# A change to a kernel

A Trainium2 kernel in Tile for eight cores. Each change is traced through the code before it is run; then its result is given, and at the end why.

## The inputs

From the reference program:

~~~python
kernel_name = 'mk_conv_seq_d1_conv_nhwc128_f3ea0d'
~~~

The reference program's inputs, by name, type and shape, before any split over the cores:

~~~text
x: bfloat16 [2, 256, 128, 128]
L0_conv_ln_t_w: bfloat16 [128]
L0_conv_ln_t_b: bfloat16 [128]
L0_conv_t_wi: bfloat16 [384, 128]
L0_conv_t_bi: bfloat16 [384]
L0_conv_t_wo: bfloat16 [128, 128]
L0_conv_t_bo: bfloat16 [128]
L0_conv_ln_f_w: bfloat16 [128]
L0_conv_ln_f_b: bfloat16 [128]
L0_conv_f_wi: bfloat16 [384, 128]
L0_conv_f_bi: bfloat16 [384]
L0_conv_f_wo: bfloat16 [128, 128]
L0_conv_f_bo: bfloat16 [128]
L0_conv_ln_n_w: bfloat16 [128]
L0_conv_ln_n_b: bfloat16 [128]
L0_conv_w1: bfloat16 [512, 128]
L0_conv_b1: bfloat16 [512]
L0_conv_w2: bfloat16 [128, 512]
L0_conv_b2: bfloat16 [128]
~~~

## The kernel

This version passes the check below. Lines that stand in the diff are not repeated here, as marked.

~~~python
import numpy as np
import ml_dtypes
from concourse import mybir, bass
from concourse.libnrt import PhysicalAddress, get_fabric, logical_to_physical_core_id
BF = mybir.dt.bfloat16
F32 = mybir.dt.float32
ACT = mybir.ActivationFunctionType
ALU = mybir.AluOpType
EPS = 1e-5
SCALE = 1.0 / float(np.sqrt(32.0))
NEG = -30000.0
P = "L0_conv_"
def input_shard_spec():
    return {}
def peer(arm, rank):
    base = arm.logical - arm.logical % 8
    return PhysicalAddress.from_phys(logical_to_physical_core_id(base + rank, arm.node_id_4))
def mask_of(a, b):
    return get_fabric().get_dma_mask(a.rid, int(a.se_id), b.rid, int(b.se_id))
def kernel(tc, ins, outs):
    nc = tc.nc
    out = outs[0]
    x = ins["x"]
    PE, VE, SC, GP, SP = nc.tensor, nc.vector, nc.scalar, nc.gpsimd, nc.sync
    k = np.arange(128)
    causal = np.where(k[None, :] >= k[:, None], 0.0, NEG)
    fk = 4 * (k % 32) + k // 32
    band = np.where(np.abs(fk[None, :] - fk[:, None]) <= 16, 0.0, NEG)
    cst = np.concatenate([np.eye(128), causal, band], axis=1).astype(ml_dtypes.bfloat16)
    cst_d = nc.inline_tensor(cst)
    rd = nc.dram_tensor("rd", [2, 256, 128, 128], BF)
    import contextlib
    es = contextlib.ExitStack()
    with es:
# ... lines 35 to 60 stand in the diff
        def load(name, rows):
            n = rows // 128
            t = cp.tile([128, n, 128], BF, name="ld_" + name)
            SC.dma_start(out=t[:], in_=ins[P + name][:, :].rearrange("(n p) c -> p n c", p=128))
            return t
        def col(name, n):
            t = cp.tile([128, n], BF, name="col_" + name)
            SC.dma_start(out=t[:], in_=ins[P + name][:].rearrange("(n p) -> p n", p=128))
            return t
        wi_d = {"t": load("t_wi", 384)}
        lnw = {"t": col("ln_t_w", 1)}
        lnb = {"t": col("ln_t_b", 1)}
        bi = {"t": col("t_bi", 3)}
        wo_d = {"t": load("t_wo", 128)}
        wi_d["f"] = load("f_wi", 384)
        lnw["f"], lnb["f"], bi["f"] = col("ln_f_w", 1), col("ln_f_b", 1), col("f_bi", 3)
        wo_d["f"] = load("f_wo", 128)
        w1_d = load("w1", 512)
        lnw["n"], lnb["n"] = col("ln_n_w", 1), col("ln_n_b", 1)
        b1c = col("b1", 4)
        w2_d = cp.tile([128, 4, 128], BF, name="w2_d")
        SC.dma_start(out=w2_d[:], in_=ins[P + "w2"][:, :].rearrange("p (n c) -> p n c", n=4))
# ... lines 83 to 91 stand in the diff
        VE.memset(ones_row[:], 0.0)
        VE.memset(ones_row[0:1, :], 1.0)
        def wT(src, n, name, scale=None, keep=False):
            ps = psM.tile([128, n, 128], BF, tag="m", name="ps_" + name)
            for i in range(n):
                PE.transpose(ps[:, i], src[:, i], ident)
            raw = None
            if scale is None or keep:
                raw = cp.tile([128, n, 128], BF, name=name + "_raw")
                VE.tensor_copy(raw[:], ps[:])
            if scale is None:
                return raw, raw
            o = cp.tile([128, n, 128], BF, name=name)
            VE.tensor_scalar_mul(o[:], ps[:], scale)
            return raw, o
        def vec(lhs_list, rhs, add, name, dt=F32):
            n = len(lhs_list)
            ps = psM.tile([128, 512], F32, tag="m", name="psv_" + name)
            for i, l in enumerate(lhs_list):
                PE.matmul(ps[:, i:i + 1], lhsT=l, rhs=rhs, start=True, stop=True)
            o = cp.tile([128, n], dt, name=name)
            VE.tensor_tensor(o[:], ps[:, 0:n], add, ALU.add)
            return o
        def bias_row(lhs_col, wT_raw, bname, name):
            row = cp.tile([128, 128], BF, name=name + "_row")
            VE.memset(row[:], 0.0)
            SC.dma_start(out=row[0:1, :], in_=ins[P + bname][:].rearrange("(o c) -> o c", o=1))
            if lhs_col is not None:
                ps = psM.tile([128, 512], F32, tag="m", name="psr_" + name)
                PE.matmul(ps[0:1, 0:128], lhsT=lhs_col, rhs=wT_raw, start=True, stop=True)
                VE.tensor_tensor(row[0:1, :], ps[0:1, 0:128], row[0:1, :], ALU.add)
            rep = cp.tile([128, 4, 128], BF, name=name)
            VE.tensor_copy(rep[:], row[:].unsqueeze(1).to_broadcast([128, 4, 128]))
            return rep
        W = {}
        def prep(s):
            wraw, wT_ = wT(wi_d[s], 3, f"wi{s}", scale=lnw[s][:, 0:1], keep=True)
            _, woT = wT(wo_d[s], 1, f"wo{s}")
            bq = vec([wraw[:, 0]], lnb[s][:, 0:1], bi[s][:, 0:1], f"bq{s}")
            bv = vec([wraw[:, 2]], lnb[s][:, 0:1], bi[s][:, 2:3], f"bv{s}", BF)
# ... lines 132 to 353 stand in the diff
~~~

## The check

Each version is built for the chip and then run in the instruction-level simulator with its race detector on. The run must end, and the outputs must be finite and agree with the reference within bounds. A version can fail by a data race, a semaphore race, a deadlock, NaN or inf, wrong values, a read of memory that it has not written, or a refusal by the build. The simulator fills memory that was never written with NaN and refuses most reads of bytes that still belong to an earlier tile. Tile gives a tile its slot at its first write; tiles of one tag take their slots in the order in which the code first writes them, while other ready work may be reordered; a deadlock over slots is found when the kernel is built. The race detector takes semaphore waits and drains, with what follows from them, as order. Queue order serves between TensorE's matmuls and transposes, except in the row-tile case below; on another engine it does not order a compute instruction's write after an earlier compute instruction's read, whatever the distance. It also counts as data races, when nothing orders them, two engines on one PSUM bank and 32-partition quadrant, reads included; two matmuls from different row tiles of one tiling mode into one bank and quadrant; and two Pool instructions in which different Q7 cores both read or both write the same 16 partitions, the cores being counted from each operand's start partition. A wait on an engine's compute instruction covers its earlier compute instructions. Most reads of SBUF or PSUM bytes last written under another tensor's name are refused, padding included.

## Change 1, to the kernel above

~~~diff
--- before.py
+++ after.py
@@ -35,26 +35,27 @@
         pool = lambda name, bufs: es.enter_context(tc.sbuf_pool(name=name, bufs=bufs))
         cp = pool("cp", 1)
         big = pool("big", 1)
-        sm = pool("sm", 4)
+        sm = pool("sm", 6)
         xp = pool("xp", 3)
         qp = pool("qp", 3)
-        pp = pool("pp", 3)
-        hp = pool("hp", 2)
-        yp = pool("yp", 3)
+        pp = pool("pp", 10)
+        hp = pool("hp", 4)
+        mp = pool("mp", 2)
+        mt = pool("mt", 8)
+        mk = pool("mk", 6)
         psS = es.enter_context(tc.psum_pool(name="psS", bufs=2))
         psM = es.enter_context(tc.psum_pool(name="psM", bufs=4))
         xs = big.tile([128, 2, 2, 2048], BF, name="xs")
         xF = big.tile([128, 2, 8, 512], BF, name="xF")
         sb = [big.tile([128, 8, 512], BF, name=f"sb{b}") for b in range(2)]
         rb = [big.tile([128, 8, 512], BF, name=f"rb{b}") for b in range(2)]
-        x1 = [big.tile([128, 8, 512], BF, name=f"x1_{b}") for b in range(2)]
-        x2 = [big.tile([128, 8, 512], BF, name=f"x2_{b}") for b in range(2)]
         pid = nc.sync.partition_id()
         for b in range(2):
-            for h in range(2):
-                SP.dma_start(
-                    out=xs[:, b, h],
-                    in_=x[b, h * 128:(h + 1) * 128, bass.ds(pid * 16, 16), :].rearrange("t f c -> t (f c)"))
+            for u in range(2):
+                for h in range(2):
+                    SP.dma_start(
+                        out=xs[:, b, h, u * 1024:(u + 1) * 1024],
+                        in_=x[b, h * 128:(h + 1) * 128, bass.ds(pid * 16 + u * 8, 8), :].rearrange("t f c -> t (f c)"))
         cs = cp.tile([128, 384], BF, name="cs")
         SC.dma_start(out=cs[:], in_=cst_d[:, :])
         ident, causal_t, band_t = cs[:, 0:128], cs[:, 128:256], cs[:, 256:384]
@@ -83,9 +84,10 @@
         for b in range(2):
             SP.dma_start(
                 out=xF[:, b],
-                in_=x[b, bass.ds(pid * 32, 32), :, :].rearrange("(m t) (p j) c -> t p m (j c)", t=4, j=4)
-                .rearrange("t p m e -> (t p) m e") if False else
-                x[b, bass.ds(pid * 32, 32), :, :].rearrange("t f c -> (t f c)").rearrange("(m p e) -> p m e", p=128, e=512))
+                in_=x[b, bass.ds(pid * 32, 32), :, :].rearrange("t f c -> (t f c)").rearrange("(m p e) -> p m e", p=128, e=512))
+        def exp_ln_table():
+            SC.add_instruction(mybir.InstLoadActFuncSet(
+                name=nc.get_next_instruction_name(), act_func_set_id=6, ins=[], outs=[]))
         eps_t = cp.tile([128, 1], F32, name="eps_t")
         VE.memset(eps_t[:], EPS)
         ones_row = cp.tile([128, 128], BF, name="ones_row")
@@ -132,222 +134,381 @@
             bo = bias_row(bv[:], woT[:, 0], s + "_bo", f"bo{s}")
             W[s] = dict(wq=wT_[:, 0], wk=wT_[:, 1], wv=wT_[:, 2], wo=woT[:, 0], bq=bq, bo=bo)
         prep("t")
-        prep("f")
-        w1raw, w1T = wT(w1_d, 4, "w1", scale=lnw["n"][:, 0:1], keep=True)
-        _, w2T = wT(w2_d, 4, "w2")
-        b1v = vec([w1raw[:, i] for i in range(4)], lnb["n"][:, 0:1], b1c[:], "b1v")
-        b2r = bias_row(None, None, "b2", "b2r")
-        va = [cp.tile([128, 4, 4, 33], BF, name=f"va{i}") for i in range(3)]
+        def prep_mlp():
+            w1raw, W["w1T"] = wT(w1_d, 4, "w1", scale=lnw["n"][:, 0:1], keep=True)
+            _, W["w2T"] = wT(w2_d, 4, "w2")
+            W["b1v"] = vec([w1raw[:, i] for i in range(4)], lnb["n"][:, 0:1], b1c[:], "b1v")
+            W["b2r"] = bias_row(None, None, "b2", "b2r")
+        va = [cp.tile([128, 4, 4, 33], BF, name=f"va{i}") for i in range(4)]
         for t in va:
             VE.memset(t[:, :, :, 32:33], 1.0)
         va_i = [0]
-        def stats(aps):
-            n = len(aps)
-            st = sm.tile([128, 16, 6], F32, name="st")
+        def stats_raw(st, i0, aps):
             for i, a in enumerate(aps):
-                VE.bn_stats(st[:, i, :], a)
+                VE.bn_stats(st[:, i0 + i, :], a)
+        def fin_a(st, n):
             t1 = sm.tile([128, 16], F32, name="t1")
             t2 = sm.tile([128, 16], F32, name="t2")
-            rs = sm.tile([128, 16], F32, name="rs")
-            nm = sm.tile([128, 16], F32, name="nm")
             me, mo, ve, vo = st[:, :n, 1], st[:, :n, 4], st[:, :n, 2], st[:, :n, 5]
             VE.tensor_tensor(t1[:, :n], me, mo, ALU.subtract)
             VE.scalar_tensor_tensor(t1[:, :n], t1[:, :n], 32.0, t1[:, :n], ALU.mult, ALU.mult)
             VE.tensor_tensor(t2[:, :n], ve, vo, ALU.add)
             VE.tensor_tensor(t1[:, :n], t1[:, :n], t2[:, :n], ALU.add)
+            VE.tensor_tensor(t2[:, :n], me, mo, ALU.add)
+            return t1, t2
+        def fin_b(t1, n):
+            rs = mk.tile([128, 16], F32, name="rs")
             SC.activation(rs[:, :n], t1[:, :n], ACT.Ln, bias=eps_t[:, 0:1], scale=1.0 / 128)
             SC.activation(rs[:, :n], rs[:, :n], ACT.Exp, scale=-0.5)
-            VE.tensor_tensor(t2[:, :n], me, mo, ALU.add)
+            return rs
+        def fin_c(t2, rs, n):
+            nm = mk.tile([128, 16], F32, name="nm")
             VE.scalar_tensor_tensor(nm[:, :n], t2[:, :n], -0.5, rs[:, :n], ALU.mult, ALU.mult)
-            return rs, nm
-        def norm_T(aps, rs, nm, i0, eng, rows=False):
-            xh = xp.tile([128, 4, 128], BF, name="xh")
+            return nm
+        def fin(st, n):
+            t1, t2 = fin_a(st, n)
+            rs = fin_b(t1, n)
+            return rs, fin_c(t2, rs, n)
+        def norm(aps, rs, nm, i0, eng=GP, pl=xp):
+            xh = pl.tile([128, 4, 128], BF, name="xh")
             for i, a in enumerate(aps):
                 eng.tensor_scalar(xh[:, i], a, rs[:, i0 + i:i0 + i + 1], nm[:, i0 + i:i0 + i + 1], ALU.mult, ALU.add)
+            return xh
+        def transp(xh, rows=False, pl=xp):
             ps = psM.tile([128, 4, 128], BF, tag="m", name="xhT_ps")
             for i in range(4):
                 PE.transpose(ps[:, i], xh[:, i], ident)
-            xT = xp.tile([128, 4, 128], BF, name="xT")
+            xT = pl.tile([128, 4, 128], BF, name="xT")
             if rows:
-                VE.tensor_copy(xT[:].rearrange("p i (j a) -> p i j a", j=4), ps[:].rearrange("p j (i a) -> p i j a", i=4))
+                SC.copy(xT[:].rearrange("p i (j a) -> p i j a", j=4), ps[:].rearrange("p j (i a) -> p i j a", i=4))
             else:
                 VE.tensor_copy(xT[:], ps[:])
             return xT
-        def qkv(xT, w, vcols):
+        def mk_q(xT, w, on_act):
             q = qp.tile([128, 4, 128], BF, name="q")
-            kk = qp.tile([128, 4, 128], BF, name="k")
-            v = va[va_i[0] % 3]
-            va_i[0] += 1
             ps = psM.tile([128, 4, 128], F32, tag="m", name="q_ps")
             PE.matmul(ps[:], lhsT=w["wq"], rhs=xT[:], start=True, stop=True)
-            VE.tensor_scalar_add(q[:], ps[:], w["bq"][:, 0:1])
+            if on_act:
+                SC.activation(q[:], ps[:], ACT.Identity, bias=w["bq"][:, 0:1])
+            else:
+                VE.tensor_scalar_add(q[:], ps[:], w["bq"][:, 0:1])
+            return q
+        def mk_k(xT, w):
+            kk = qp.tile([128, 4, 128], BF, name="k")
             ps = psM.tile([128, 4, 128], F32, tag="m", name="k_ps")
             PE.matmul(ps[:], lhsT=w["wk"], rhs=xT[:], start=True, stop=True)
             SC.copy(kk[:], ps[:])
+            return kk
+        def mk_v(xT, w, on_act):
+            v = va[va_i[0] % 4]
+            va_i[0] += 1
             ps = psM.tile([128, 4, 128], F32, tag="m", name="v_ps")
             for i in range(4):
-                PE.matmul(ps[:, i], lhsT=vcols(i), rhs=w["wv"], start=True, stop=True)
-            VE.tensor_copy(v[:, :, :, 0:32], ps[:].rearrange("p i (h d) -> p i h d", h=4))
-            return q, kk, v
+                PE.matmul(ps[:, i], lhsT=xT[:, i], rhs=w["wv"], start=True, stop=True)
+            vs = ps[:].rearrange("p i (h d) -> p i h d", h=4)
+            if on_act:
+                SC.copy(v[:, :, :, 0:32], vs)
+            else:
+                VE.tensor_copy(v[:, :, :, 0:32], vs)
+            return v
         def onorm(o_ps, o_sb, n):
             r = sm.tile([128, 2, 4], F32, name="r")
             VE.reciprocal(r[:, :n], o_ps[:, :n, :, 32])
             VE.tensor_tensor(o_sb, o_ps[:, :n, :, 0:32], r[:, :n].unsqueeze(3).to_broadcast([128, n, 4, 32]), ALU.mult)
-        def t_pair(b, u, j, rs, nm):
-            fs = [8 * u + j, 8 * u + 4 + j]
-            aps = [xs[:, b, h, f * 128:(f + 1) * 128] for f in fs for h in range(2)]
-            i0 = 4 * j
-            xT = norm_T(aps, rs, nm, i0, GP)
-            w = W["t"]
-            q, kk, v = qkv(xT, w, lambda i: xT[:, i])
-            o_sb = xp.tile([128, 4, 4, 32], BF, name="o_sb")
-            for s in range(2):
-                pr = []
-                for hp_ in range(2):
-                    S = psS.tile([128, 2, 512], F32, tag="S", name="S")
-                    for hh in range(2):
-                        PE.matmul(S[:, hh, 0:384].rearrange("p (a c) -> p a c", c=128)[:, 0:3:2, :], lhsT=ident,
-                                  rhs=causal_t.unsqueeze(1).to_broadcast([128, 2, 128]), start=True, stop=True,
-                                  skip_group_check=True)
-                    for hh in range(2):
-                        h = 2 * hp_ + hh
-                        hs = slice(32 * h, 32 * h + 32)
-                        PE.matmul(S[:, hh, 0:256], lhsT=kk[hs, 2 * s], rhs=q[hs, 2 * s:2 * s + 2],
-                                  start=False, stop=True, skip_group_check=True)
-                        PE.matmul(S[:, hh, 256:384], lhsT=kk[hs, 2 * s + 1], rhs=q[hs, 2 * s + 1],
-                                  start=False, stop=True, skip_group_check=True)
-                    pt = pp.tile([128, 2, 384], BF, name="pt")
-                    SC.activation(pt[:], S[:, :, 0:384], ACT.Exp, scale=SCALE)
-                    pr.append(pt)
-                o_ps = psM.tile([128, 2, 4, 33], F32, tag="m", name="o_ps")
-                for qt in range(2):
-                    for h in range(4):
-                        pt = pr[h // 2]
-                        if qt == 0:
-                            PE.matmul(o_ps[:, 0, h], lhsT=pt[:, h % 2, 0:128], rhs=v[:, 2 * s, h], start=True, stop=True)
-                        else:
-                            PE.matmul(o_ps[:, 1, h], lhsT=pt[:, h % 2, 128:256], rhs=v[:, 2 * s, h], start=True, stop=False)
-                            PE.matmul(o_ps[:, 1, h], lhsT=pt[:, h % 2, 256:384], rhs=v[:, 2 * s + 1, h], start=False, stop=True)
-                onorm(o_ps, o_sb[:, 2 * s:2 * s + 2], 2)
+        def o_transp(o_sb):
             ps = psM.tile([128, 4, 128], BF, tag="m", name="oT_ps")
             for i in range(4):
                 PE.transpose(ps[:, i], o_sb[:, i].rearrange("p h d -> p (h d)"), ident)
-            pos = 4 * j + 2 * u
-            dst = sb[b][:].rearrange("p s (t f) -> p s t f", f=16)[:, :, :, pos:pos + 2]
-            src = ps[:].rearrange("p (q h) (s t) -> p h s t q", q=2, s=4)
-            for h in range(2):
-                VE.tensor_copy(dst[:, 4 * h:4 * h + 4], src[:, h])
-        def t_half(b):
-            for u in range(2):
-                order = [(f, h) for j in range(4) for f in (8 * u + j, 8 * u + 4 + j) for h in range(2)]
-                rs, nm = stats([xs[:, b, h, f * 128:(f + 1) * 128] for f, h in order])
+            return ps
+        class St:
+            pass
+        def t_tiles(u, j):
+            return [(f, h) for f in (8 * u + j, 8 * u + 4 + j) for h in range(2)]
+        tst = {}
+        def t_bn(b, u, j):
+            if j == 0:
+                tst[b, u] = mk.tile([128, 16, 6], F32, name="st")
+            stats_raw(tst[b, u], 4 * j, [xs[:, b, h, f * 128:(f + 1) * 128] for f, h in t_tiles(u, j)])
+        def t_item(b, u, j):
+            d = St()
+            w = W["t"]
+            def f_norm():
+                if (b, u) == (0, 0):
+                    st = mk.tile([128, 16, 6], F32, name="st")
+                    stats_raw(st, 0, [xs[:, b, h, f * 128:(f + 1) * 128] for f, h in t_tiles(u, j)])
+                    rs, nm = fin(st, 4)
+                    i0 = 0
+                else:
+                    rs, nm = tst[b, u]
+                    i0 = 4 * j
+                d.xh = norm([xs[:, b, h, f * 128:(f + 1) * 128] for f, h in t_tiles(u, j)], rs, nm, i0)
+            def f_next():
+                n = 2 * b + u + 1
+                if n < 4:
+                    t_bn(n // 2, n % 2, j)
+                    if j == 3:
+                        tst[n // 2, n % 2] = fin(tst[n // 2, n % 2], 16)
+            def f_T():
+                d.xT = transp(d.xh)
+            def f_q():
+                d.q = mk_q(d.xT, w, False)
+            def f_k():
+                d.k = mk_k(d.xT, w)
+            def f_v():
+                d.v = mk_v(d.xT, w, False)
+            d.pr = {}
+            def f_S(s):
+                def f():
+                    S = [psS.tile([128, 2, 512], F32, tag="S", name="S") for _ in range(2)]
+                    for hh in range(2):
+                        PE.matmul(S[1][:, hh, 0:384].rearrange("p (a c) -> p a c", c=128)[:, 0:3:2, :], lhsT=ident,
+                                  rhs=causal_t.unsqueeze(1).to_broadcast([128, 2, 128]), start=True, stop=True,
+                                  skip_group_check=True)
+                    for part in range(2):
+                        for hp_ in range(2):
+                            for hh in range(2):
+                                h = 2 * hp_ + hh
+                                hs = slice(32 * h, 32 * h + 32)
+                                if part == 0:
+                                    if hp_ == 0:
+                                        PE.matmul(S[hp_][:, hh, 0:256], lhsT=d.k[hs, 2 * s], rhs=d.q[hs, 2 * s:2 * s + 2],
+                                                  start=True, stop=True)
+                                    else:
+                                        PE.matmul(S[hp_][:, hh, 0:128], lhsT=d.k[hs, 2 * s], rhs=d.q[hs, 2 * s],
+                                                  start=False, stop=True, skip_group_check=True)
+                                        PE.matmul(S[hp_][:, hh, 128:256], lhsT=d.k[hs, 2 * s], rhs=d.q[hs, 2 * s + 1],
+                                                  start=True, stop=True, skip_group_check=True)
+                                else:
+                                    PE.matmul(S[hp_][:, hh, 256:384], lhsT=d.k[hs, 2 * s + 1], rhs=d.q[hs, 2 * s + 1],
+                                              start=hp_ == 0, stop=True, skip_group_check=True)
+                    for hp_ in range(2):
+                        pt = pp.tile([128, 2, 512], BF, tag="pt", name="pt")
+                        SC.activation(pt[:, :, 0:384], S[hp_][:, :, 0:384], ACT.Exp, scale=SCALE)
+                        if hp_ == 0:
+                            dg = pt[:, :, 0:384].rearrange("p g (a c) -> p g a c", c=128)[:, :, 0:3:2, :]
+                            GP.affine_select(out=dg, in_=dg, pattern=[[0, 2], [0, 2], [1, 128]], compare_op=ALU.is_ge,
+                                             fill=0.0, base=0, channel_multiplier=-1)
+                        d.pr[s, hp_] = pt
+                return f
+            def f_PV(s):
+                def f():
+                    if s == 0:
+                        d.o = xp.tile([128, 4, 4, 32], BF, name="o_sb")
+                    o_ps = psM.tile([128, 2, 4, 33], F32, tag="m", name="o_ps")
+                    for h in range(4):
+                        pt = d.pr[s, h // 2]
+                        PE.matmul(o_ps[:, 0, h], lhsT=pt[:, h % 2, 0:128], rhs=d.v[:, 2 * s, h], start=True, stop=True)
+                        PE.matmul(o_ps[:, 1, h], lhsT=pt[:, h % 2, 128:256], rhs=d.v[:, 2 * s, h], start=True, stop=False)
+                        PE.matmul(o_ps[:, 1, h], lhsT=pt[:, h % 2, 256:384], rhs=d.v[:, 2 * s + 1, h], start=False, stop=True)
+                    onorm(o_ps, d.o[:, 2 * s:2 * s + 2], 2)
+                return f
+            def f_oT():
+                ps = o_transp(d.o)
+                pos = 4 * j + 2 * u
+                dst = sb[b][:].rearrange("p s (t f) -> p s t f", f=16)[:, :, :, pos:pos + 2]
+                src = ps[:].rearrange("p (q h) (s t) -> p h s t q", q=2, s=4)
+                for h in range(2):
+                    VE.tensor_copy(dst[:, 4 * h:4 * h + 4], src[:, h])
+            ops = [(0, 0.5, f_norm), (0, 11, f_next), (1, 1, f_T), (2, 2, f_q), (2, 3, f_k), (2, 7, f_v),
+                   (3, 0, f_S(0)), (3, 6, f_S(1)), (4, 5, f_PV(0)), (4, 8, f_PV(1)), (5, 9, f_oT)]
+            if u == 1 and j == 3:
+                ops.append((5, 30, lambda: exchange(b)))
+            return ops
+        def f_item(b, m):
+            d = St()
+            w = W["f"]
+            xm = xF[:, b, m].rearrange("p (j c) -> p j c", j=4)
+            tiles = [xm[:, j] for j in range(4)]
+            def f_ro():
+                rv = rb[b][:].rearrange("p r (t j a) -> p j t r a", j=4, a=4)
+                d.ro = xp.tile([128, 4, 128], BF, name="ro")
                 for j in range(4):
-                    t_pair(b, u, j, rs, nm)
-        def f_macro(b, m):
-            w = W["f"]
-            ps = psM.tile([128, 4, 128], F32, tag="m", name="p1_ps")
-            PE.matmul(ps[:], lhsT=ones_row[:], rhs=W["t"]["bo"][:], start=True, stop=True)
-            rv = rb[b][:].rearrange("p r (t j a) -> p j t r a", j=4, a=4)
-            ro = xp.tile([128, 4, 128], BF, name="ro")
+                    GP.tensor_copy(d.ro[:, j].rearrange("p (t r a) -> p t r a", t=4, r=8), rv[:, j, 4 * m:4 * m + 4])
+            def f_p1():
+                ps = psM.tile([128, 4, 128], F32, tag="m", name="p1_ps")
+                PE.matmul(ps[:], lhsT=ones_row[:], rhs=W["t"]["bo"][:], start=True, stop=True)
+                for j in range(4):
+                    PE.matmul(ps[:, j], lhsT=d.ro[:, j], rhs=W["t"]["wo"], start=False, stop=True,
+                              skip_group_check=True)
+                VE.tensor_tensor(xm, ps[:], xm, ALU.add)
+                d.st = mk.tile([128, 16, 6], F32, name="st")
+                stats_raw(d.st, 0, tiles)
+            def f_fa():
+                d.t1, d.t2 = fin_a(d.st, 4)
+            def f_fb():
+                d.rs = fin_b(d.t1, 4)
+            def f_fc():
+                d.nm = fin_c(d.t2, d.rs, 4)
+                d.xh = norm(tiles, d.rs, d.nm, 0)
+            def f_T():
+                d.xT = transp(d.xh, rows=True)
+            def f_q():
+                d.q = mk_q(d.xT, w, True)
+            def f_k():
+                d.k = mk_k(d.xT, w)
+            def f_v():
+                d.v = mk_v(d.xT, w, True)
+            def f_S():
+                S = [psS.tile([128, 2, 512], F32, tag="S", name="S") for _ in range(2)]
+                for hp_ in range(2):
+                    for hh in range(2):
+                        PE.matmul(S[hp_][:, hh], lhsT=ident, rhs=band_t.unsqueeze(1).to_broadcast([128, 4, 128]),
+                                  start=True, stop=True)
+                for i in range(4):
+                    for h in range(4):
+                        hs = slice(32 * h, 32 * h + 32)
+                        PE.matmul(S[h // 2][:, h % 2, i * 128:(i + 1) * 128], lhsT=d.k[hs, i],
+                                  rhs=d.q[hs, i], start=False, stop=True, skip_group_check=True)
+                d.pr = []
+                for hp_ in range(2):
+                    pt = pp.tile([128, 2, 512], BF, tag="pt", name="pt")
+                    SC.activation(pt[:], S[hp_][:], ACT.Exp, scale=SCALE)
+                    d.pr.append(pt)
+            def f_PV(i2):
+                def f():
+                    if i2 == 0:
+                        d.o = xp.tile([128, 4, 4, 32], BF, name="o_sb")
+                    o_ps = psM.tile([128, 2, 4, 33], F32, tag="m", name="o_ps")
+                    for ii in range(2):
+                        i = 2 * i2 + ii
+                        for h in range(4):
+                            PE.matmul(o_ps[:, ii, h], lhsT=d.pr[h // 2][:, h % 2, i * 128:(i + 1) * 128], rhs=d.v[:, i, h],
+                                      start=True, stop=True)
+                    onorm(o_ps, d.o[:, 2 * i2:2 * i2 + 2], 2)
+                return f
+            def f_oT():
+                ps = o_transp(d.o)
+                d.oT = xp.tile([128, 4, 128], BF, name="oT")
+                SC.copy(d.oT[:].rearrange("p j (i a) -> p i j a", i=4), ps[:].rearrange("p i (j a) -> p i j a", j=4))
+            def f_p2():
+                ps = psM.tile([128, 4, 128], F32, tag="m", name="p2_ps")
+                PE.matmul(ps[:], lhsT=ones_row[:], rhs=w["bo"][:], start=True, stop=True)
+                for j in range(4):
+                    PE.matmul(ps[:, j], lhsT=d.oT[:, j], rhs=w["wo"], start=False, stop=True, skip_group_check=True)
+                VE.tensor_tensor(xm, ps[:], xm, ALU.add)
+                g, gi = gof[b, m]
+                if gi == 0:
+                    mst[g] = mk.tile([128, 16, 6], F32, name="st")
+                stats_raw(mst[g], 4 * gi, tiles)
+            return [(0, 0.6, f_ro), (1, 7, f_p1), (2, 0.1, f_fa), (2, 0.3, f_fb), (2, 1.5, f_fc), (3, 1, f_T),
+                    (4, 2, f_q), (4, 3, f_k), (4, 5, f_v), (5, 0.2, f_S), (6, 4, f_PV(0)), (6, 6, f_PV(1)),
+                    (7, 8, f_oT), (8, 10, f_p2)]
+        groups_m = [[(0, 0), (0, 1), (0, 2), (0, 3)], [(0, 4), (0, 5), (0, 6), (0, 7)],
+                    [(1, 0), (1, 1), (1, 2), (1, 3)], [(1, 4), (1, 5)], [(1, 6), (1, 7)]]
+        gof = {bm: (g, i) for g, ms in enumerate(groups_m) for i, bm in enumerate(ms)}
+        mst, mfin, mxh, mxT, mhT = {}, {}, {}, {}, {}
+        def g_fin(g):
+            mfin[g] = fin(mst[g], 4 * len(groups_m[g]))
+        def g_norm(g, i, eng=None):
+            b, m = groups_m[g][i]
+            rs, nm = mfin[g]
+            mxh[g, i] = norm([xF[:, b, m, j * 128:(j + 1) * 128] for j in range(4)], rs, nm, 4 * i, eng or GP, mp)
+        def g_T(g, i):
+            mxT[g, i] = transp(mxh[g, i], pl=mt)
+        def g_h(g, p, ib):
+            if ib == 0:
+                mhT[g, p] = hp.tile([128, 4, 2, 512], BF, name="hT")
+            hps = psS.tile([128, 2, 512], F32, tag="S", name="hps")
+            for i in range(2):
+                PE.matmul(hps[:, i], lhsT=W["w1T"][:, ib], rhs=mxT[g, 2 * p + i][:], start=True, stop=True)
+            SC.activation(mhT[g, p][:, ib], hps[:], ACT.Gelu, bias=W["b1v"][:, ib:ib + 1])
+        def g_y(g, i):
+            b, m = groups_m[g][i]
+            ps = psM.tile([128, 4, 128], F32, tag="m", name="y_ps")
+            PE.matmul(ps[:], lhsT=ones_row[:], rhs=W["b2r"][:], start=True, stop=True)
             for j in range(4):
-                GP.tensor_copy(ro[:, j].rearrange("p (t r a) -> p t r a", t=4, r=8), rv[:, j, 4 * m:4 * m + 4])
-            for j in range(4):
-                PE.matmul(ps[:, j], lhsT=ro[:, j], rhs=W["t"]["wo"], start=False, stop=True,
-                          skip_group_check=True)
-            x1m = x1[b][:, m].rearrange("p (j c) -> p j c", j=4)
-            VE.tensor_tensor(x1m, ps[:], xF[:, b, m].rearrange("p (j c) -> p j c", j=4), ALU.add)
-            aps = [x1m[:, j] for j in range(4)]
-            rs, nm = stats(aps)
-            xT = norm_T(aps, rs, nm, 0, GP, rows=True)
-            q, kk, v = qkv(xT, w, lambda i: xT[:, i])
-            pr = []
-            for hp_ in range(2):
-                S = psS.tile([128, 2, 512], F32, tag="S", name="S")
-                for hh in range(2):
-                    PE.matmul(S[:, hh], lhsT=ident, rhs=band_t.unsqueeze(1).to_broadcast([128, 4, 128]),
-                              start=True, stop=True)
-                for i in range(4):
-                    for hh in range(2):
-                        h = 2 * hp_ + hh
-                        hs = slice(32 * h, 32 * h + 32)
-                        PE.matmul(S[:, hh, i * 128:(i + 1) * 128], lhsT=kk[hs, i],
-                                  rhs=q[hs, i], start=False, stop=True, skip_group_check=True)
-                pt = pp.tile([128, 2, 512], BF, name="ptf")
-                SC.activation(pt[:], S[:], ACT.Exp, scale=SCALE)
-                pr.append(pt)
-            o_sb = xp.tile([128, 4, 4, 32], BF, name="o_sb")
-            for i2 in range(2):
-                o_ps = psM.tile([128, 2, 4, 33], F32, tag="m", name="o_ps")
-                for ii in range(2):
-                    i = 2 * i2 + ii
-                    for h in range(4):
-                        PE.matmul(o_ps[:, ii, h], lhsT=pr[h // 2][:, h % 2, i * 128:(i + 1) * 128], rhs=v[:, i, h],
-                                  start=True, stop=True)
-                onorm(o_ps, o_sb[:, 2 * i2:2 * i2 + 2], 2)
-            ps = psM.tile([128, 4, 128], BF, tag="m", name="oT_ps")
-            for i in range(4):
-                PE.transpose(ps[:, i], o_sb[:, i].rearrange("p h d -> p (h d)"), ident)
-            oT = xp.tile([128, 4, 128], BF, name="oT")
-            VE.tensor_copy(oT[:].rearrange("p j (i a) -> p i j a", i=4), ps[:].rearrange("p i (j a) -> p i j a", j=4))
-            ps = psM.tile([128, 4, 128], F32, tag="m", name="p2_ps")
-            PE.matmul(ps[:], lhsT=ones_row[:], rhs=w["bo"][:], start=True, stop=True)
-            for j in range(4):
-                PE.matmul(ps[:, j], lhsT=oT[:, j], rhs=w["wo"], start=False, stop=True, skip_group_check=True)
-            VE.tensor_tensor(x2[b][:, m].rearrange("p (j c) -> p j c", j=4), ps[:], x1m, ALU.add)
-        def mlp_pair(b, mm, send):
-            hT = hp.tile([128, 4, 2, 512], BF, name="hT")
-            aps = [x2[b][:, 2 * mm + g, j * 128:(j + 1) * 128] for g in range(2) for j in range(4)]
-            rs, nm = st3[b][mm // 2]
-            xTs = [norm_T(aps[4 * g:4 * g + 4], rs, nm, 8 * (mm % 2) + 4 * g, GP) for g in range(2)]
-            for ib in range(4):
-                hps = psS.tile([128, 2, 512], F32, tag="S", name="hps")
-                for g in range(2):
-                    PE.matmul(hps[:, g], lhsT=w1T[:, ib], rhs=xTs[g][:], start=True, stop=True)
-                SC.activation(hT[:, ib], hps[:], ACT.Gelu, bias=b1v[:, ib:ib + 1])
-            for g in range(2):
-                m = 2 * mm + g
-                ps = psM.tile([128, 4, 128], F32, tag="m", name="y_ps")
-                PE.matmul(ps[:], lhsT=ones_row[:], rhs=b2r[:], start=True, stop=True)
-                for j in range(4):
-                    for ib in range(4):
-                        PE.matmul(ps[:, j], lhsT=hT[:, ib, g, j * 128:(j + 1) * 128], rhs=w2T[:, ib],
-                                  start=False, stop=True, skip_group_check=True)
-                y = yp.tile([128, 512], BF, name="y")
-                VE.tensor_tensor(y[:], ps[:].rearrange("p j c -> p (j c)"), x2[b][:, m], ALU.add)
-                send(b, m, y)
+                for ib in range(4):
+                    PE.matmul(ps[:, j], lhsT=mhT[g, i // 2][:, ib, i % 2, j * 128:(j + 1) * 128], rhs=W["w2T"][:, ib],
+                              start=False, stop=True, skip_group_check=True)
+            VE.tensor_tensor(xF[:, b, m], ps[:].rearrange("p j c -> p (j c)"), xF[:, b, m], ALU.add)
         groups = [list(range(8))]
-        with tc.collective(replica_groups=groups, shared_outs=[rb[0][:], rb[1][:], rd[:, :, :, :]], sems=18) as cc:
-            waited = [False]
-            def send(b, m, y):
-                sem = cc.sems[2 + 8 * b + m]
-                for arm in tc.SwitchCoreId([mybir.EngineType.Pool, mybir.EngineType.SP], n=128):
-                    r = arm.logical % 8
-                    t0 = 32 * r + 4 * m
-                    flat = lambda d, q: d[b, 32 * q + 4 * m:32 * q + 4 * m + 4, :, :].rearrange("t f c -> (t f c)") \
-                        .rearrange("(p e) -> p e", p=128)
-                    if r != 0:
-                        dst = peer(arm, 0)
-                        cc.remote_dma(flat(rd, r), y[:], remote_sem=sem, pid=dst.pnc, routing_id=dst.rid,
-                                      dma_engine_mask=mask_of(arm.pa, dst))
-                    else:
-                        tot = sum(bin(mask_of(peer(arm, q), arm.pa)).count("1") for q in range(1, 8))
-                        rows = lambda d: d[b].rearrange("(q t) f c -> q t f c", q=8)[:, 4 * m:4 * m + 4]
-                        cc.wait_inc(sem, tot, acquire=[rows(rd)[1:8]])
-                        SP.dma_start(out=flat(out, 0), in_=y[:])
-                        for q in range(1, 8):
-                            SP.dma_start(out=flat(out, q), in_=flat(rd, q))
-            for b in range(2):
-                t_half(b)
+        with tc.collective(replica_groups=groups, shared_outs=[rb[0][:], rb[1][:], rd[:, :, :, :]],
+                           sems=2 + len(groups_m)) as cc:
+            def exchange(b):
                 inc = cc.remote_dma_broadcast_einops(rb[b][:], sb[b][:], remote_sem=cc.sems[b],
                                                      rearrange="R p S a -> S p R a")
                 cc.wait_inc(cc.sems[b], inc, acquire=[rb[b][:]])
-            st3 = {}
-            for b in range(2):
-                st3[b] = []
-                for m in range(8):
-                    f_macro(b, m)
-                    if m % 4 == 3:
-                        st3[b].append(stats([x2[b][:, mm, j * 128:(j + 1) * 128]
-                                             for mm in range(m - 3, m + 1) for j in range(4)]))
-                for mm in range(4):
-                    mlp_pair(b, mm, send)
+            def send(g):
+                b, m0 = groups_m[g][0]
+                n = len(groups_m[g])
+                sem = cc.sems[2 + g]
+                def reg(d, q):
+                    t0 = 32 * q + 4 * m0
+                    return d[b, t0:t0 + 4 * n, :, :].rearrange("t f c -> (t f c)")
+                flat = lambda d, q: reg(d, q).rearrange("(m p e) -> p m e", p=128, e=512)
+                lin = lambda d, q: reg(d, q).rearrange("(p e) -> p e", p=16)
+                for arm in tc.SwitchCoreId([mybir.EngineType.Pool, mybir.EngineType.SP], n=128):
+                    r = arm.logical % 8
+                    if r != 0:
+                        dst = peer(arm, 0)
+                        cc.remote_dma(flat(rd, r), xF[:, b, m0:m0 + n], remote_sem=sem, pid=dst.pnc,
+                                      routing_id=dst.rid, dma_engine_mask=mask_of(arm.pa, dst))
+                    else:
+                        tot = sum(bin(mask_of(peer(arm, q), arm.pa)).count("1") for q in range(1, 8))
+                        rows = rd[b].rearrange("(q t) f c -> q t f c", q=8)[:, 4 * m0:4 * (m0 + n)]
+                        cc.wait_inc(sem, tot, acquire=[rows[1:8]])
+                        SP.dma_start(out=flat(out, 0), in_=xF[:, b, m0:m0 + n])
+                        for q in range(1, 8):
+                            SP.dma_start(out=lin(out, q), in_=lin(rd, q))
+            waves = {}
+            seq = [0]
+            def add(wv, pos, fn, *args):
+                seq[0] += 1
+                waves.setdefault(wv, []).append((pos, seq[0], fn, args))
+            def block(wv, g, gy):
+                n = len(groups_m[g]) if g is not None else 0
+                for u in range(max(n // 2 * 4, 1)):
+                    if g is not None:
+                        add(wv, u, g_h, g, u // 4, u % 4)
+                    if gy is not None and u % 2 == 1 and u // 2 < len(groups_m[gy]):
+                        add(wv, u, g_y, gy, u // 2)
+                if g is not None:
+                    add(wv, 50, exp_ln_table)
+                if gy is not None:
+                    done = max(n // 2 * 4, 1) // 2
+                    for i in range(done, len(groups_m[gy])):
+                        add(wv, 60, g_y, gy, i)
+                    add(wv, 70, send, gy)
+            T0, F0 = 0, 16
+            add(1, 40, lambda: prep("f"))
+            add(3, 40, prep_mlp)
+            items = [(0, u, j) for u in range(2) for j in range(4)] + [(1, u, j) for u in range(2) for j in range(4)]
+            lazy = {}
+            def t_op(i, k):
+                if i not in lazy:
+                    lazy[i] = t_item(*items[i]) if i < 16 else f_item(*fitems[i - 16])
+                lazy[i][k][2]()
+            fitems = [(b, m) for b in range(2) for m in range(8)]
+            T_SHAPE = [(0, 0.5), (0, 11), (1, 1), (2, 2), (2, 3), (2, 7), (3, 0), (3, 6), (4, 5), (4, 8), (5, 9), (5, 30)]
+            F_SHAPE = [(0, 0.6), (1, 7), (2, 0.1), (2, 0.3), (2, 1.5), (3, 1), (4, 2), (4, 3), (4, 5), (5, 0.2), (6, 4),
+                       (6, 6), (7, 8), (8, 10)]
+            for i in range(16):
+                n = 12 if i in (7, 15) else 11
+                for k_ in range(n):
+                    add(i + T_SHAPE[k_][0], T_SHAPE[k_][1], t_op, i, k_)
+            for i in range(16):
+                for k_ in range(14):
+                    add(F0 + i + F_SHAPE[k_][0], F_SHAPE[k_][1], t_op, 16 + i, k_)
+            last = F0 + 15 + 8
+            prev = None
+            bw = 0
+            for g, ms in enumerate(groups_m):
+                n = len(ms)
+                b, m = ms[-1]
+                w8 = F0 + 8 * b + m + 8
+                add(w8 + 1, 0.05, g_fin, g)
+                for i in range(n):
+                    tail = w8 + 1 > last
+                    wi = w8 + 1 + (0 if tail else i)
+                    add(wi, 1.7, g_norm, g, i, VE if tail else None)
+                    add(wi + 1, 9, g_T, g, i)
+                bw = w8 + 2 + (0 if w8 + 1 > last else n) + 0.5
+                block(bw, g, prev)
+                prev = g
+            block(bw + 1, None, prev)
+            exp_ln_table()
+            E = mybir.EngineType
+            with tc.manual_schedule(engines={E.PE, E.Activation, E.DVE, E.Pool}):
+                for wv in sorted(waves):
+                    for pos, _, fn, args in sorted(waves[wv], key=lambda t: t[:2]):
+                        fn(*args)
~~~

### Trace

1. Hunks in order.
 - Pools: `sm` 6, `pp` 10, `hp` 4, new `mp` 2, `mt` 8, `mk` 6; `x1`, `x2` and `yp` go. The `xs` load is split by `u`.
 - The `xF` load expression is simplified; `exp_ln_table` is added.
 - `prep_mlp` is deferred, `va` grows to 4, and stats, norm, transpose and q/k/v are split.
 - `t_item`: causal mask by matmul for `S[1]`, by `GP.affine_select` for the first pair; new start flags.
 - `f_item`: residuals are written in place in `xF`.
 - MLP groups `g_fin`, `g_norm`, `g_T`, `g_h`, `g_y`; tags `xh` (mp), `xT` (mt), `hT` (hp), `hps` (psS).
 - `send` per group, with 2+5 semaphores; waves sorted by position and issued under `tc.manual_schedule`.

2. Loads. For b, h, u the slice `u * 1024:(u + 1) * 1024` takes 8 frequencies of 128 channels, 1024 elements. The two u cover 0:2048. The `xF` expression equals the former else branch. Both close.

3. Is the Pool select legal and correct? `dg` is an SBUF view [128,2,2,128] of `pt`, columns 0:128 and 256:384. The value is column minus partition, kept at >= 0, which equals `k[None, :] >= k[:, None]`. Pool touches no PSUM here. Closed.

4. Written bits in `S[1]`, one bank per `hh`. The mask matmul with `start=True` sets bits on columns 0:128 and 256:384. Then 0:128 with `start=False` adds to the mask. Then `PE.matmul(S[hp_][:, hh, 128:256], ... start=True` goes into the same bank. The Trainium skill's PSUM page states that such a start clears the bits of the whole 2 KiB bank on the written quadrants, data untouched. In part 1, 256:384 runs with `start=hp_ == 0`, which is False, onto cleared bits and overwrites. The mask of the second diagonal block is lost for heads 2 and 3, in every item. No select follows for `hp_ == 1`. The values are finite and wrong, provided the kernel reaches a run.

5. Row tiles: heads 0 to 3 use four row groups, with `hp_` and `hh` giving four different banks, so no two row tiles share one. `o_ps[:, 1, h]` opens and closes in adjacent instructions, so no other start comes between. Closed.

6. Rotating tiles of the attention items. `pt`: four per T item, made in wave i+3 and read by wave i+4, 8 live against 10. `va`: written at i+2, read at i+4 position 8, three live against 4. `q`, `k`, `xh`, `xT`, `o_sb`, `ro`, `oT`: two live against 3. A group's `st` spans about five allocations against 6. These fit.

7. MLP waves by hand, with `F0` = 16 and `last` = 39.
 - g0: last (0,3), w8 = 27, bw = 27+2+4+0.5 = 33.5.
 - g1: last (0,7), w8 = 31, bw = 37.5.
 - g2: last (1,3), w8 = 35, bw = 41.5.
 - g3: last (1,5), w8 = 37, bw = 37+2+2+0.5 = 41.5.
 - g4: last (1,7), w8 = 39, a tail since 40 > 39, bw = 39+2+0+0.5 = 41.5.
 Three blocks share wave 41.5: `block(41.5, 2, 1)`, `block(41.5, 3, 2)` and `block(41.5, 4, 3)`. The sort by position and sequence interleaves them.

8. Tag `xh` in `mp`, 2 slots. In wave 40 `VE` writes (4,0) and (4,1) while (2,3) and (3,1) wait for `g_T` at position 9. Does that lock? PE's transposes need only finished norms and `psM` slots freed by earlier work, so PE proceeds and frees both. `xT` in `mt`: 4+2+2 = 8 tiles live before 41.5, against 8. Closed.

9. Tag `hT` in `hp`, 4 slots. g0's two are read out by `g_y(0, ...)` in wave 37.5. Entering 41.5, `mhT[1,0]` and `mhT[1,1]` hold two slots. Position 0 issues `g_h(2,0,0)`, `g_h(3,0,0)`, `g_h(4,0,0)`. The first two Gelu writes take the remaining slots. The third needs `mhT[1,0]` released, which needs `g_y(1,0)` at position 1 and `g_y(1,1)` at position 3.

10. Can PE reach position 3? `hps` has psS slots A and B. (2,0,0) takes A, (3,0,0) takes B, and (4,0,0) takes A after the first Gelu. Position 1 in order: `g_h(2,0,1)` takes B after the second Gelu; `g_y(1,0)` runs; `g_h(3,0,1)` needs A. A is held by (4,0,0), whose Gelu waits for an `hT` slot. PE therefore waits on the Activation engine, and that engine waits on `g_y(1,1)`, queued behind on PE. The order of both engines is fixed by `manual_schedule(engines={E.PE, E.Activation, ...})`, so no other work can break the cycle.

11. Same wave, the data order: `g_y(2,0)` stands at position 1 and reads `mhT[2,0][:, ib]` for ib 0 to 3, whereas `g_h(2,0,2)` and `g_h(2,0,3)` stand at positions 2 and 3. It reads parts not yet written. This too is a fault, but of a run.

12. Sends: in each block that has a `gy`, `send` sits at position 70, after the block's `g_y` calls, and `tot` counts seven peers' mask bits, one remote DMA each per group. No semaphore fault shows.

13. Ranking. The slot cycle of steps 9 and 10 follows from the printed counts and is met when the kernel is built. The unwritten read of step 11 and the lost mask of step 4 would need a run. The forecast is a deadlock at build; the main doubt is how strictly the manual schedule holds code order.

Verdict before the run: it deadlocks (chance of passing: 3 in 100).

### Result

The version deadlocked.

~~~text
concourse.bass_interp.DeadlockException: Deadlock detected!
Tile hT_4761 (needed by I-4765, InstActivation from kernel.py::414) is waiting for a slot of tag 'hT' (without tag= or offset=, a tile's tag is its name) of pool 'hp' (bufs=4); all of that tag's slots are held by hT_4250, hT_4305, hT_4751, hT_4756.
Tile hps_4789 (needed by I-4790, InstMatmult from kernel.py::413) is waiting for a slot of tag 'S' of pool 'psS' (bufs=2); all of that tag's slots are held by hps_4762, hps_4766.
If the tiles on a line above must be live at the same time, raise bufs= for their tag or give some of them another tag.
Core 0, ins I-4769, InstActivation from kernel.py::414 deadlocked waiting for instruction I-4765, InstActivation from kernel.py::414 to start in instruction I-4769
Core 0, ins I-4791, InstMatmult from kernel.py::413 deadlocked waiting for instruction I-4790, InstMatmult from kernel.py::413 to start in instruction I-4791
Core 0, ins I-4792, InstActivation from kernel.py::414 deadlocked waiting for instruction I-4791, InstMatmult from kernel.py::413 to complete in instruction I-4792
Core 0, ins I-4792, InstActivation from kernel.py::414 deadlocked waiting for instruction I-4790, InstMatmult from kernel.py::413 to complete in instruction I-4792
Core 0, ins I-4792, InstActivation from kernel.py::414 deadlocked waiting for instruction I-4769, InstActivation from kernel.py::414 to start in instruction I-4792
Core 0, ins I-4794, InstMatmult from kernel.py::418 deadlocked waiting for instruction I-4791, InstMatmult from kernel.py::413 to start in instruction I-4794
Core 0, ins I-4795, InstMatmult from kernel.py::421 deadlocked waiting for instruction I-4794, InstMatmult from kernel.py::418 to start in instruction I-4795
Core 0, ins I-4796, InstMatmult from kernel.py::421 deadlocked waiting for instruction I-4769, InstActivation from kernel.py::414 to complete in instruction I-4796
[cut]
~~~

## Trying a fix

Steps 7, 9 and 10 found it: `hT_4761` is (4,0,0), behind `hT_4250` and `hT_4305` of group 1 and two new tiles; `hps_4789` is (3,0,1). Blocks sharing wave 41.5 need separate waves, which also cures step 11. Step 4's `start=True` is mended too.

~~~diff
--- before.py
+++ after.py
@@ -278,5 +278,5 @@
                                                   start=False, stop=True, skip_group_check=True)
                                         PE.matmul(S[hp_][:, hh, 128:256], lhsT=d.k[hs, 2 * s], rhs=d.q[hs, 2 * s + 1],
-                                                  start=True, stop=True, skip_group_check=True)
+                                                  start=False, stop=True, skip_group_check=True)
                                 else:
                                     PE.matmul(S[hp_][:, hh, 256:384], lhsT=d.k[hs, 2 * s + 1], rhs=d.q[hs, 2 * s + 1],
@@ -503,5 +503,5 @@
                     add(wi, 1.7, g_norm, g, i, VE if tail else None)
                     add(wi + 1, 9, g_T, g, i)
-                bw = w8 + 2 + (0 if w8 + 1 > last else n) + 0.5
+                bw = max(bw + 1, w8 + 2 + (0 if w8 + 1 > last else n) + 0.5)
                 block(bw, g, prev)
                 prev = g
~~~

The blocks fall in waves 33.5, 37.5, 41.5, 42.5, 43.5 and 44.5, so each `g_y` follows its whole `g_h` group and at most four `hT` tiles are live. With `start=False`, columns 128:256 overwrite on clear bits and the second diagonal block keeps its mask. No tile or byte is added. What remains is a fault that the build-time deadlock hid, perhaps in the per-group sends or the table loads. Chance of passing: 77 in 100.

The patched version passed the check.

The run confirms that the block waves build and that the patched version's outputs stay within bounds; it was not run on a chip. The `bw` line cures the deadlock and step 11's early read. It gives up the interleaving of the blocks of groups 2, 3 and 4. More `hp` slots alone would leave step 11's fault. No run tested the `start=False` hunk alone, so its need is not proven by the check.

## Why change 1 failed

A slot frees only after the last use of its tile, here by the last reader. The message reports every slot of `hT` and of `S` held. An engine in a fixed order cannot pass a waiting instruction to reach the reader that would free the slot.

Before the change, `mlp_pair` issued both readers of its one `hT` before the next call opened another, and no manual schedule fixed the order of TensorE and the Activation engine.

On a chip. The build stops while the instructions are being ordered, so no program exists and nothing reaches a chip.

The trace in hindsight. The forecast was right, and by the real cause. Steps 7, 9 and 10 decided it.

No run shown tests step 4: the first run stopped at build, and the patched version changes the start flag together with the waves. Its reading of bits cleared over the whole bank follows the skill's PSUM page, and by that page a chip would lose the mask.

Step 1 calls `hps` a tag. It is the tile's name; the code gives it `tag="S"`, so it shares the two slots of `psS` with the score tiles, as the message says. Whether the check would notice the loss, the printed text does not say.

Step 11's early `g_y(2,0)` is real in the failing version. The patched version lacks it, since that call moves to 42.5.

Step 6's eight live `pt` is only an upper bound. In code order `f_PV(0)` at position 5 comes before the next item's `f_S(1)` at position 6, so six are live; its conclusion stands.

The result settles step 13's doubt about manual order.

To carry over. When hand-scheduled blocks get computed wave numbers, compute every group's number, the short tail groups included. Where two coincide, count live tiles per tag in the merged order and look for a release queued behind the waiting instruction.
